# A change to a kernel

A Trainium2 kernel in raw Bass. Each change is traced through the code before it is run; then its result is given, and at the end why.

## The inputs

From the reference program:

~~~python
kernel_name = 'mk_metaformer_d2_conv_nhwc128_r4_13f1d5'
~~~

The reference program's inputs, by name, type and shape:

~~~text
x: float32 [1, 128, 128, 32]
L0_conv_mask: float32 [1, 128, 128]
L0_conv_ln1_w: float32 [32]
L0_conv_ln1_b: float32 [32]
L0_conv_pi_w: float32 [32, 32]
L0_conv_pi_b: float32 [32]
L0_conv_gi_w: float32 [32, 32]
L0_conv_gi_b: float32 [32]
L0_conv_ln2_w: float32 [16]
L0_conv_ln2_b: float32 [16]
L0_conv_po_w: float32 [16, 32]
L0_conv_po_b: float32 [32]
L0_conv_go_w: float32 [16, 32]
L0_conv_go_b: float32 [32]
L0_ffn_W: float32 [32, 32]
L0_ffn_V: float32 [32, 32]
L0_ffn_gamma: float32 [32]
L0_ffn_beta: float32 [32]
L1_conv_mask: float32 [1, 128, 128]
L1_conv_ln_in_w: float32 [32]
L1_conv_ln_in_b: float32 [32]
L1_conv_w_ap: float32 [32, 32]
L1_conv_b_ap: float32 [32]
L1_conv_w_ag: float32 [32, 32]
L1_conv_b_ag: float32 [32]
L1_conv_w_bp: float32 [32, 32]
L1_conv_b_bp: float32 [32]
L1_conv_w_bg: float32 [32, 32]
L1_conv_b_bg: float32 [32]
L1_conv_ln_out_w: float32 [32]
L1_conv_ln_out_b: float32 [32]
L1_conv_w_z: float32 [32, 32]
L1_conv_b_z: float32 [32]
L1_conv_w_g: float32 [32, 32]
L1_conv_b_g: float32 [32]
L1_ffn_router_w: float32 [32, 8]
L1_ffn_router_b: float32 [8]
L1_ffn_expert_w: float32 [8, 32, 32]
L1_ffn_expert_b: float32 [8, 32]
~~~

## The kernel

This version passes the check below. Parts that the changes do not touch are left out, as marked.

~~~python
from contextlib import ExitStack
import concourse.bass as bass
from concourse import mybir
ALU = mybir.AluOpType
ACT = mybir.ActivationFunctionType
AX = mybir.AxisListType
F32 = mybir.dt.float32
BF16 = mybir.dt.bfloat16
I32 = mybir.dt.int32
P = 128
C = 32
# ... lines 12 to 17 stand in the diff
EXPERTS = 8
CHUNK = 16
NCHUNKS = P * P // CHUNK
FIRST = 4
SWEPT = CHUNK - FIRST
EPS_LN = 1e-5
# ... lines 24 to 27 left out
RAW = {"A": (0, 64), "C": (64, 192), "G": (192, 224), "Z": (224, 256), "R": (256, 264),
       "E": (264, 520), "W": (520, 552), "V": (552, 584), "gamma": (584, 585), "beta": (585, 586)}
NRAW = 586
RAW_O = (520, 584)
NROW = 584
LN_OF = {"A": 0, "C": 1, "G": 1, "Z": 2, "R": None, "E": None}
def build(nc, a, out):
    ctx = ExitStack()
    with ctx:
        def sb(name, shape, dt=F32):
            return ctx.enter_context(nc.sbuf_tensor(name, shape, dt))
# ... lines 39 to 41 left out
        centred = sb("centred", [P, P * C])
# ... lines 43 to 47 left out
        xn = sb("xn", [P, 2, GROUP, P])
        xt = sb("xt", [P, 2, GROUP, P])
        sg = sb("sg", [P, 2, BANK])
# ... lines 51 to 56 left out
        rstd = sb("rstd", [P, P])
# ... lines 58 to 62 left out
        xd = gated[:, 0:C, :]
        ident = sb("ident", [P, P])
# ... lines 65 to 67 left out
        rep16 = sb("rep16", [D2, P])
# ... lines 69 to 72 left out
        raw_o = sb("raw_o", [D2 + 1, 2 * C])
        raw_os = sb("raw_os", [D2, 2 * C])
# ... lines 75 to 77 left out
        w_o = sb("w_o", [P, 2, 2 * S, C])
        w_c = sb("w_c", [P, 2, S, 2 * C])
        w_g = sb("w_g", [P, S, C])
        w_z = sb("w_z", [P, S, C])
        w_r = sb("w_r", [P, S, EXPERTS])
        w_e = sb("w_e", [P, S, EXPERTS * C])
        w_b = sb("w_b", [P, S, C])
        v_b = sb("v_b", [P, S, C])
        w_bt = sb("w_bt", [P, P])
        w_bs = sb("w_bs", [P, P])
        v_t = sb("v_t", [P, P])
# ... lines 89 to 94 stand in the diff
        b_rest = sb("b_rest", [P, NROW])
        b_rest2 = sb("b_rest2", [P, NROW])
        rows = sb("rows", [P, NROW], BF16)
        rows_a = sb("rows_a", [P, 2, S, C], BF16)
# ... lines 99 to 114 left out
        def bank(b, n=1):
            return ps[:, b * BANK:(b + n) * BANK]
# ... lines 117 to 123 left out
        consts = sem("consts")
# ... lines 125 to 171 left out
        def chain(eng, ins):
            steps[0] += 1
            ins.then_inc(dve_step, 1)
            eng.wait_ge(dve_step, steps[0])
        class Norm:
            def __init__(self, name, chans, scale, eps):
                self.chans, self.scale, self.eps = chans, scale, eps
                self.meaned = sem(name + "_meaned")
                self.centred = sem(name + "_centred")
# ... lines 181 to 189 left out
        def bcast(v, n):
            return v.unsqueeze(2).to_broadcast([P, v.shape[1], n])
        def norm_dve(dve, nm, src, ready):
            cbuf = centred[:, 0:P * nm.chans]
            sbuf = squares[:, 0:P * nm.chans]
            def second(q):
                dve.wait_ge(nm.squared, q + 1)
                dve.tensor_reduce(var[:, q * QT:(q + 1) * QT], tok(sbuf, q, nm.chans), AX.X,
                                  ALU.add).then_inc(nm.varied, 1)
# ... lines 199 to 208 left out
            dve.wait_ge(nm.centred, QUARTERS - 1)
            q = QUARTERS - 1
            dve.tensor_tensor(tok(cbuf, q, nm.chans), src(q), bcast(mean[:, q * QT:(q + 1) * QT], nm.chans),
                              ALU.subtract).then_inc(nm.centred, 1)
# ... lines 213 to 215 left out
            dve.tensor_scalar(sd[:, :], var[:, :], nm.scale / nm.chans, nm.eps, ALU.mult,
                              ALU.add).then_inc(nm.varied, 1)
# ... lines 218 to 221 left out
            dve.scalar_tensor_tensor(rstd[:, :], newton[:, :], 1.5, rstd2[:, :], ALU.add,
                                     ALU.mult).then_inc(nm.done, 1)
            dve.wait_ge(nm.done, 1)
        def norm_pool(pool, nm, src):
            cbuf = centred[:, 0:P * nm.chans]
            for q in range(QUARTERS - 1):
                pool.wait_ge(nm.meaned, q + 1)
                pool.tensor_tensor(tok(cbuf, q, nm.chans), src(q),
                                   bcast(mean[:, q * QT:(q + 1) * QT], nm.chans),
                                   ALU.subtract).then_inc(nm.centred, 1)
        def norm_act(act, nm, meanwhile=None):
            n = QT * nm.chans
            for q in range(QUARTERS):
                act.wait_ge(nm.centred, q + 1)
# ... lines 236 to 241 left out
        PIECES = ((0, 32), (32, 64), (64, 96), (96, 128))
        LAST = len(PIECES) - 1
        def piece(t, p):
            lo, hi = PIECES[p]
            return t[:, lo:hi]
        def tokens(t, p, chans):
            lo, hi = PIECES[p]
            return t.rearrange("p (j c) -> p j c", c=chans)[:, lo:hi, :]
        def take_mean(dve, nm, src, p, ready, centre=False):
            ready(p)
            chain(dve, dve.tensor_reduce(piece(sums, p), piece(src, p), AX.X, ALU.add))
            dve.tensor_scalar(piece(mean, p), piece(sums, p), 1.0 / nm.chans, None,
                              ALU.mult).then_inc(nm.meaned, 1)
# ... lines 255 to 257 left out
        def take_centre(eng, nm, src, p):
            eng.tensor_tensor(tokens(centred[:, 0:P * nm.chans], p, nm.chans), piece(src, p),
                              bcast(piece(mean, p), nm.chans), ALU.subtract).then_inc(nm.centred, 1)
# ... lines 261 to 263 left out
        def take_square(act, nm, p):
            act.wait_ge(nm.centred, p + 1)
            lo, hi = PIECES[p]
            act.activation(squares[:, lo * nm.chans:hi * nm.chans], centred[:, lo * nm.chans:hi * nm.chans],
                           ACT.Square).then_inc(nm.squared, 1)
        def take_var(dve, nm, p):
# ... lines 270 to 272 left out
            dve.tensor_scalar(piece(sd, p), piece(var, p), nm.scale / nm.chans, nm.eps, ALU.mult,
                              ALU.add).then_inc(nm.varied, 1)
# ... lines 275 to 277 left out
        def take_rstd(dve, nm, p):
# ... lines 279 to 283 left out
            dve.scalar_tensor_tensor(piece(rstd, p), nw, 1.5, r2, ALU.add, ALU.mult).then_inc(nm.done, 1)
        def fused_dve(dve, nm, src, ready, scale, gate, centre=False, meanwhile=None, late=None):
# ... lines 286 to 332 left out
        def fused_pool(pool, nm, src, work):
            pool.wait_ge(nm.centred, 1)
# ... lines 335 to 339 left out
        def fused_act(act, nm, copy, gate, centre=False):
            take_square(act, nm, 0)
            if centre:
                take_square(act, nm, 1)
                take_square(act, nm, 2)
                take_square(act, nm, 3)
                take_root(act, nm, 0)
            else:
                take_root(act, nm, 0)
                take_square(act, nm, 1)
            copy(0, 0, True)
            copy(1, 1, True)
            take_root(act, nm, 1)
            if centre:
                take_root(act, nm, 2)
                take_root(act, nm, 3)
            else:
                take_square(act, nm, 2)
            gate(0, 0, True)
            copy(2, 0, False)
            if not centre:
                take_square(act, nm, 3)
            gate(1, 1, True)
            copy(3, 1, False)
            if not centre:
                take_root(act, nm, 2)
                take_root(act, nm, 3)
            gate(2, 0, False)
            for g in range(4, GROUPS):
                copy(g, g % 2, False)
                gate(g - 1, (g - 1) % 2, False)
            gate(GROUPS - 1, 1, False)
        both = dict(scale=1.0 + EPS_LN, eps=EPS_LN * EPS_C)
        n_a = Norm("na", C, **both)
        n_o = Norm("no", D2, 1.0, EPS_LN)
        n_b = Norm("nb", C, 1.0, EPS_LN)
        n_c = Norm("nc", C, **both)
# ... lines 377 to 381 left out
        class Proj:
            def __init__(self, name):
                self.scaled = sem(name + "_scaled")
                self.turned = sem(name + "_turned")
                self.copied = sem(name + "_copied")
                self.projected = sem(name + "_projected")
                self.gates = sem(name + "_gates")
                self.masked = sem(name + "_masked")
                self.used = sem(name + "_used")
                self.added = sem(name + "_added")
        p_a, p_o, p_b, p_c, p_z, p_d = (Proj(n) for n in ("pa", "po", "pb", "pc", "pz", "pd"))
        def groups(eng, head, tail, last=True):
            head(0, 0, True)
            head(1, 1, True)
            tail(0, 0, True)
            with eng.Fori(1, GROUPS // 2) as it:
                head(2 * it, 0, False)
                tail(2 * it - 1, 1, False)
                head(2 * it + 1, 1, False)
                tail(2 * it, 0, False)
            tail(GROUPS - 1, 1, False)
# ... lines 403 to 423 left out
        def scale_group(dve, pj, width):
            ntok = 16
            def f(g, s, early):
                if not early:
                    dve.wait_ge(pj.turned, g - 1)
                src = centred[:, 0:P * width].rearrange("p (g t c) -> p g t c", t=ntok, c=width)
                r = rstd[:, :].rearrange("p (g t) -> p g t", t=ntok)
                dst = xn[:, s, :, :].rearrange("p a b -> p (a b)")[:, 0:ntok * width]
                rg = r[:, bass.ds(g, 1), :].rearrange("p a t -> p (a t)")
                dve.tensor_tensor(dst.rearrange("p (t c) -> p t c", c=width),
                                  src[:, bass.ds(g, 1), :, :].rearrange("p a t c -> p (a t) c"),
                                  bcast(rg, width), ALU.mult).then_inc(pj.scaled, 1)
            return f
        def turn_group(pe, pj, tiles=GROUP):
            def f(g, s, early):
                pe.wait_ge(pj.scaled, g + 1)
                if not early:
                    pe.wait_ge(pj.copied, g - 1)
                for t in range(tiles):
                    ins = pe.transpose(bank(s)[:, t * P:(t + 1) * P], xn[:, s, t, :], ident[:, :])
                ins.then_inc(pj.turned, 1)
            return f
        def copy_group(act, pj, tiles=GROUP):
            def f(g, s, early):
                act.wait_ge(pj.turned, g + 1)
                if not early:
                    act.wait_ge(pj.projected, g - 1)
                act.activation(xt[:, s, 0:tiles, :].rearrange("p a b -> p (a b)"),
                               bank(s)[:, 0:tiles * P], ACT.Copy).then_inc(pj.copied, 1)
            return f
# ... lines 454 to 488 left out
        def _(sp):
# ... lines 490 to 493 left out
            for dst, src in weights_a()[3:]:
                sp.dma_start(dst, src).then_inc(ld_a, 16)
# ... lines 496 to 498 left out
            for dst, src in weights():
                sp.dma_start(dst, src).then_inc(ld_w, 16)
            sp.dma_start(mask_c[:, :], a["L1_conv_mask"][0]).then_inc(ld_mc, 16)
            for g in range(GROUPS):
                sp.wait_ge(p_d.added, 4 * (g + 1))
                sp.dma_start(out[0, :, 16 * g:16 * g + 16, :], x[:, 16 * g:16 * g + 16, :]).then_inc(stored, 16)
            sp.wait_ge(stored, 16 * GROUPS)
        def split_rows(eng, chained, lo, hi):
            c = slice(lo, hi)
            chained(eng, eng.tensor_copy(b_hi[:, c], b_full[:, c]))
# ... lines 509 to 517 stand in the diff
        @block.gpsimd
        def _(pool):
            psteps = [0]
            def then(eng, ins):
                psteps[0] += 1
                ins.then_inc(pool_step, 1)
                eng.wait_ge(pool_step, psteps[0])
            def select(t, w, op, fill, base, mult, pattern):
                v = t[:, :].rearrange("p (a b) -> p a b", b=w) if w else t[:, :]
                return pool.affine_select(out=v, in_=v, compare_op=op, fill=fill, base=base,
                                          pattern=pattern, channel_multiplier=mult)
            pool.memset(blk4[:, :], 1.0)
            pool.memset(blk8[:, :], 1.0)
            pool.memset(ident[:, :], 0.0)
            pool.memset(rep32[:, :], 0.0)
            then(pool, pool.memset(rep16[:, :], 0.0))
            select(blk4, 0, ALU.is_ge, 0.0, 0, 1, [[-C, S]])
            then(pool, select(blk8, 0, ALU.is_ge, 0.0, 0, 1, [[-D2, 2 * S]]))
            select(blk4, 0, ALU.is_ge, 0.0, C - 1, -1, [[C, S]])
# ... lines 537 to 543 stand in the diff
            pool.wait_ge(ld_m, 16)
            def mask_gated(pj, msk, chans, per):
                def f(g, s, early):
                    n = 16 // per
                    for h in range(per):
                        pool.wait_ge(pj.used, per * g + h + 1)
                        m = msk[:, :].rearrange("p (g k) -> p g k", k=n)[:, bass.ds(per * g + h, 1), :]
                        v = gated[:, 0:chans, :].rearrange("p o (g k) -> p g o k", k=n)
                        v = v[:, bass.ds(per * g + h, 1), :, :].rearrange("p a o k -> p (a o) k")
                        pool.tensor_tensor(v, v, m.to_broadcast([P, chans, n]), ALU.mult).then_inc(pj.masked, 1)
                return f
            fused_pool(pool, n_a, x, mask_gated(p_a, mask_a, C, 1))
            pool.wait_ge(w_kept, 1)
            for h in range(2):
                block_diag(pool, w_o[:, h, :, :], rep_w[:, NRAW + C * h:NRAW + C * (h + 1)], blk8, 2 * S, C)
            split_rows(pool, then, *RAW_O)
# ... lines 560 to 562 left out
            def add_out(pj):
                def f(g, s, early):
                    pool.wait_ge(pj.used, g + 1)
                    v = x[:, :, :].rearrange("p (g t) c -> p g (t c)", t=16)[:, bass.ds(g, 1), :]
                    v = v.rearrange("p a n -> p (a n)")
                    pool.tensor_tensor(v, v, sg[:, s, :], ALU.add).then_inc(pj.added, 1)
                return f
            def mask_and_add(g, s, early):
                pool.wait_ge(p_o.used, g + 1)
                m = mask_a[:, :].rearrange("p (g t) -> p g t", t=16)[:, bass.ds(g, 1), :]
                v = sg[:, s, :].rearrange("p (t o) -> p t o", o=C)
                pool.tensor_tensor(v, v, bcast(m.rearrange("p a t -> p (a t)"), C),
                                   ALU.mult).then_inc(p_o.masked, 1)
                pool.wait_ge(p_o.masked, g + 1)
# ... lines 577 to 592 left out
            def scale_d(p):
                pool.wait_ge(n_d.done, p + 1)
                lo, hi = PIECES[p]
                for g in range(lo // 16, hi // 16):
                    scale_group(pool, p_d, C)(g, g % 2, g < 2)
            pool.wait_ge(n_d.centred, 1)
# ... lines 599 to 603 left out
            def reduce_experts(u, s):
# ... lines 605 to 608 left out
                pool.tensor_tensor(mine[:, :, 0:n, :], mine[:, :, 0:n, :], mine[:, :, n:2 * n, :],
                                   ALU.add).then_inc(halved, 1)
                pool.wait_ge(p_d.used, u + 1)
                for lvl in range(2):
                    pool.wait_ge(halved, 3 * u + lvl + 1)
                    n //= 2
                    pool.tensor_tensor(m[:, :, 0:n, :], m[:, :, 0:n, :], m[:, :, n:2 * n, :],
                                       ALU.add).then_inc(halved, 1)
# ... lines 617 to 619 left out
                pool.tensor_tensor(v, v, m[:, :, 0, :], ALU.add).then_inc(p_d.added, 1)
# ... lines 621 to 625 left out
        def sweep_pe(pe, stepped, state, base, first=False):
            def summed(st, k, b):
                return bank(2 + 2 * st + b)[:, 0:P]
            def step(k, b):
# ... lines 630 to 632 left out
                for st in range(2):
                    pe.wait_ge(state[st], base + k)
                    pe.matmul(summed(st, k, b), v_t[:, :], flat(y_cm, CHUNK * st + k - 1), start=False,
                              stop=True, skip_group_check=True).then_inc(stepped[st], 1)
            if first:
                for st in range(2):
                    pe.matmul(summed(st, FIRST, FIRST % 2), w_bs[:, :], x_cm[:, CHUNK * st + FIRST, :],
                              start=True, stop=True, skip_group_check=True).then_inc(stepped[st], 1)
                begin = FIRST + 1
            else:
                pe.matmul(summed(0, 0, 0), w_bs[:, :], x_cm[:, 0, :], start=True, stop=False,
                          skip_group_check=True)
                pe.matmul(summed(0, 0, 0), v_next[:, :], ends[:, 1:P + 1], start=False, stop=False,
                          skip_group_check=True)
                pe.matmul(summed(0, 0, 0), v_wrap[:, :], ends[:, 0:P], start=False, stop=True,
                          skip_group_check=True).then_inc(stepped[0], 1)
                pe.matmul(summed(1, 0, 0), w_bs[:, :], x_cm[:, CHUNK, :], start=True, stop=False,
                          skip_group_check=True)
                pe.matmul(summed(1, 0, 0), v_t[:, :], ends[:, P + 1:2 * P + 1], start=False, stop=True,
                          skip_group_check=True).then_inc(stepped[1], 1)
# ... lines 653 to 659 left out
        def sweep_act(act, stepped, state, base, first=0):
            for k in range(first, CHUNK):
                for st in range(2):
                    act.wait_ge(stepped[st], base + k + 1)
                    act.activation(y_cm[:, CHUNK * st + k, :], bank(2 + 2 * st + k % 2)[:, 0:P],
                                   ACT.Sigmoid, bias=bn[:, 9:10]).then_inc(state[st], 1)
# ... lines 666 to 671 left out
        def _(pe):
            def repeat(dst, src, lhs, signal=None):
                ins = pe.matmul(dst, lhs, src, start=True, stop=True, skip_group_check=True)
                if signal:
                    ins.then_inc(signal, 1)
            pe.wait_ge(consts, 1)
# ... lines 678 to 681 left out
            pe.wait_ge(a_built, 1)
            def bias_into(b, key, start=True):
                lo, hi = RAW_O if key == "O" else RAW[key]
                r = rows[:, lo:hi]
# ... lines 686 to 712 stand in the diff
                        for t in range(per):
                            n = BANK // per
                            ins = pe.matmul(b[:, t * n:(t + 1) * n], xt[:, s, per * h + t, :], mms,
                                            start=False, stop=(t == per - 1), skip_group_check=True)
                    ins.then_inc(pj.projected, 1)
                return f
            groups(pe, turn_group(pe, p_a),
                   project(p_a, "A", w_a[:, :, :, :].rearrange("p h s c -> p (h s c)"), 2))
            pe.wait_ge(w_scaled, 1)
            pe.wait_ge(p_a.copied, GROUPS)
            repeat(bank(6), raw_s[:, 0:BANK], rep32[:, :])
            repeat(bank(7)[:, 0:NRAW - BANK], raw_s[:, BANK:NRAW], rep32[:, :])
            repeat(bank(7)[:, NRAW - BANK:NRAW - BANK + 2 * C], raw_os[:, :], rep16[:, :])
            repeat(bank(7)[:, 256:256 + 2 * C], raw_o[:, :], lhs_b[0:D2 + 1, 3, :])
            for key in ("C", "G", "Z", "R", "E"):
                lo, hi = RAW[key]
                ln = LN_OF[key]
                repeat(bank(0)[:, lo - 64:hi - 64], raw[:, lo:hi], lhs_b[:, 4 if ln is None else ln, :],
                       w_repeated if key == "E" else None)
            pe.wait_ge(p_a.masked, GROUPS)
            for q in range(4):
                if q == 3:
                    pe.wait_ge(w_kept, 1)
                for t in range(4):
                    ins = pe.transpose(bank((q + 1) % 4)[:, t * P:(t + 1) * P], gated[:, 4 * q + t, :], ident[:, :])
                ins.then_inc(e_turn, 1)
            for d in range(8):
                b = bank(6 + d // 4)
                ins = pe.matmul(b[:, (d % 4) * P:(d % 4 + 1) * P], gated[:, 16 + d, :], gated[:, 24 + d, :],
                                start=True, stop=True, skip_group_check=True)
            pe.wait_ge(e_copy_a, 2)
            pe.wait_ge(e_copy_v, 2)
            for d in range(8):
                b = bank(4 + d // 4)
                ins = pe.matmul(b[:, (d % 4) * P:(d % 4 + 1) * P], gated_t[:, d, :], gated_t[:, 8 + d, :],
# ... lines 748 to 755 stand in the diff
                         ident[:, :]).then_inc(wv_turned, 1)
            pe.wait_ge(wv_kept, 1)
            def wx(g, s, early):
                pe.wait_ge(p_b.copied, g + 1)
                if not early:
                    pe.wait_ge(p_b.used, g - 1)
                v = x_cm.rearrange("p (g t) i -> p g (t i)", t=GROUP)[:, bass.ds(g, 1), :]
                pe.matmul(bank(2 + s), w_bt[:, :], v.rearrange("p a n -> p (a n)"), start=True,
                          stop=True).then_inc(p_b.projected, 1)
            groups(pe, turn_group(pe, p_b), wx)
# ... lines 766 to 785 left out
            pe.transpose(bank(6)[0:1, 0:P], dmax[:, :], ident[:, :]).then_inc(flag_turned, 1)
# ... lines 787 to 796 left out
                for g in (0, 1, 2, 3, 4, 5, 7):
                    turn_y(g).then_inc(y_again, 1)
            turn_y(6).then_inc(y_turn, 1)
            pe.wait_ge(rest_built, 1)
# ... lines 801 to 820 stand in the diff
            def c_products(q):
                b = bank(4 + q % 2)
                pe.wait_ge(f_copy_a, q + 1)
                pe.wait_ge(f_copy_v, q + 1)
                if q >= 2:
                    pe.wait_ge(f_kept, q - 1)
                for t in range(4):
                    ins = pe.matmul(b[:, t * P:(t + 1) * P], gated_t[:, 4 * q + t, :],
                                    gated_t[:, C + 4 * q + t, :], start=True, stop=True, skip_group_check=True)
                ins.then_inc(f_prod, 1)
            for q in range(8):
# ... lines 832 to 834 left out
                for t in range(4):
                    pe.transpose(bank(q % 2)[:, t * P:(t + 1) * P], gated[:, 4 * q + t, :], ident[:, :])
                for t in range(4):
                    ins = pe.transpose(bank(2 + q % 2)[:, t * P:(t + 1) * P], gated[:, C + 4 * q + t, :],
                                       ident[:, :])
# ... lines 840 to 843 left out
            def project_z(g, s, early):
                pe.wait_ge(p_z.copied, g + 1)
                if not early:
                    pe.wait_ge(p_z.used, g - 1)
# ... lines 848 to 852 left out
                ins.then_inc(p_z.projected, 1)
            groups(pe, turn_group(pe, p_z), project_z)
            pe.wait_ge(p_z.used, GROUPS)
            for b in range(2):
                bias_into(bank(2 + b), "R")
            def router(g):
                pe.wait_ge(p_d.copied, g + 1)
                if g == GROUPS - 2:
                    pe.wait_ge(chosen, 2)
                for t in range(GROUP):
# ... lines 863 to 865 left out
                    ins = pe.matmul(bank(2, 2)[:, at:at + n], xd[:, u, :],
                                    w_r[:, :, :].rearrange("p s e -> p (s e)"), start=False, stop=True,
                                    skip_group_check=True)
                if g % 2:
                    ins.then_inc(d_logits, 1)
            turn = turn_group(pe, p_d)
            def experts(u):
# ... lines 873 to 883 stand in the diff
                turn(g, g % 2, g < 2)
                if g:
                    router(g - 1)
                if g == GROUPS - 3:
# ... lines 888 to 893 left out
        def _(act):
            for dst, src in weights_a()[:3]:
                act.dma_start(dst, src).then_inc(ld_a, 16)
            def gates(pj, nbank):
                def f(g, s, early):
                    act.wait_ge(pj.projected, g + 1)
                    if not early:
                        act.wait_ge(gates_free[pj], g - 1)
                    v = bank(2 + 2 * s, 2).rearrange("p (t h n) -> p t h n", h=2, n=nbank)[:, :, 1, :]
# ... lines 903 to 909 stand in the diff
                act.activation(rep_w[:, :], bank(6, 2)[:, 0:NRAW + 2 * C], ACT.Copy)
                act.activation(b_full[:, 520:584], bank(7)[:, 256:320], ACT.Copy)
                act.activation(b_full[:, 64:520], bank(0)[:, 0:456], ACT.Copy).then_inc(w_kept, 1)
            keep_weights()
            for n, q in enumerate((0, 2)):
# ... lines 915 to 921 stand in the diff
                act.activation(v_t[:, :], bank(6)[:, P:2 * P], ACT.Copy)
                act.activation(v_next[:, C:P], bank(6)[:, P:2 * P - C], ACT.Copy)
                act.activation(v_wrap[P - C:P, 0:C], bank(6)[P - C:P, 2 * P - C:2 * P],
                               ACT.Copy).then_inc(wv_kept, 1)
            norm_act(act, n_b, keep_wv)
            def copy_b(g, s, early):
                act.wait_ge(p_b.turned, g + 1)
                v = x_cm.rearrange("p (g t) i -> p g (t i)", t=GROUP)[:, bass.ds(g, 1), :]
                act.activation(v.rearrange("p a n -> p (a n)"), bank(s), ACT.Copy).then_inc(p_b.copied, 1)
# ... lines 931 to 943 left out
            def copy_c(g, s, early):
                act.wait_ge(p_c.turned, g + 1)
                if not early:
                    act.wait_ge(halves, 2 * g - 2)
                act.activation(xt[:, s, :, :].rearrange("p a b -> p (a b)"), bank(s),
                               ACT.Copy).then_inc(p_c.copied, 1)
            def gates_c(g, s, early):
                act.wait_ge(gate_ready, g + 1)
                v = out_gate[:, :, :].rearrange("p (g t) c -> p g (t c)", t=16)[:, bass.ds(g, 1), :]
                act.activation(v.rearrange("p a n -> p (a n)"), bank(6 + s), ACT.Sigmoid)\
                   .then_inc(gate_kept, 1)
                for h in range(2):
# ... lines 956 to 963 stand in the diff
                act.wait_ge(f_prod, q + 1)
                act.activation(prod[:, 4 * P * q:4 * P * (q + 1)], bank(4 + q % 2),
                               ACT.Copy).then_inc(f_kept, 1)
            for q in range(8):
# ... lines 968 to 973 left out
            fused_act(act, n_z, copy_group(act, p_z), nothing)
            def copy_d(g, s, early):
                act.wait_ge(p_d.turned, g + 1)
                v = xd.rearrange("p (g t) i -> p g (t i)", t=GROUP)[:, bass.ds(g, 1), :]
                act.activation(v.rearrange("p a n -> p (a n)"), bank(s), ACT.Copy).then_inc(p_d.copied, 1)
# ... lines 979 to 996 left out
            for g in range(5, GROUPS):
                copy_d(g, g % 2, False)
            for q in range(1, QUARTERS):
                exp_d(q)
# ... lines 1001 to 1012 stand in the diff
                return dve.tensor_scalar(raw_s[:, lo:hi], raw[0:C, lo:hi], lnv[:, 2 * n:2 * n + 1], None,
                                         ALU.mult)
            def x_ready(p):
                dve.wait_ge(ld_x[PIECES[p][0] // QT], 16)
# ... lines 1017 to 1019 left out
            def build_a():
                dve.wait_ge(a_repeated, 2)
                dve.wait_ge(consts, 1)
                for h in range(2):
                    block_diag(dve, w_a[:, h, :, :], bank(6)[:, C * h:C * (h + 1)], blk4, S, C)
                dve.tensor_scalar(avg4[:, :], bank(7)[:, 0:P], 1.0 / S, None, ALU.mult)
                chain(dve, dve.tensor_copy(b_full[:, 0:64], bank(6)[:, 64:128]))
                split_rows(dve, chain, 0, 64)
                dve.tensor_copy(rows_a[:, :, :, :], rows[:, 0:64].rearrange("p (h o) -> p h o", h=2)
                                .unsqueeze(2).to_broadcast([P, 2, S, C])).then_inc(a_built, 1)
            def gate_a(g, s, early):
                dve.wait_ge(p_a.gates, g + 1)
                v = bank(2 + 2 * s, 2).rearrange("p (u h s o) -> p u h s o", u=4, h=2, s=S)[:, :, 0, :, :]
                o = gated[:, 0:C, :].rearrange("p o (g k) -> p g k o", k=16)[:, bass.ds(g, 1), :, :]
                o = o.rearrange("p a (u s) o -> p (a u) s o", s=S)
                dve.tensor_tensor(o, v, sg[:, s, :].rearrange("p (u s o) -> p u s o", u=4, s=S),
                                  ALU.mult).then_inc(p_a.used, 1)
            def scale_rest():
                dve.wait_ge(ld_w, 16 * len(weights()))
                dve.tensor_copy(raw_s[:, 256:NRAW], raw[0:C, 256:NRAW])
                dve.tensor_copy(lhs_b[0:D2, 3, :], lnv[0:D2, 7:8].to_broadcast([D2, P]))
                dve.tensor_scalar(raw_os[:, :], raw_o[0:D2, :], lnv[0:D2, 6:7], None, ALU.mult)
                ln_weights(64, 224, 1)
                ln_weights(224, 256, 2).then_inc(w_scaled, 1)
            fused_dve(dve, n_a, x, x_ready, scale_group(dve, p_a, C), gate_a, meanwhile=build_a,
                      late=scale_rest)
            for n, q in enumerate((1, 3)):
                dve.wait_ge(e_turn, q + 1)
                dve.tensor_copy(gated_t[:, 4 * q:4 * q + 4, :].rearrange("p a b -> p (a b)"),
                                bank((q + 1) % 4)).then_inc(e_copy_v, 1)
            dve.wait_ge(e_prod, 1)
# ... lines 1051 to 1058 stand in the diff
                dve.wait_ge(p_o.added, 2 * (q + 1))
            norm_dve(dve, n_b, x_q, x_added)
            def scale_b(g, s, early):
                if not early:
                    dve.wait_ge(p_b.turned, g - 1)
                src = centred[:, :].rearrange("p (s g t c) -> p g s t c", s=S, t=GROUP, c=C)
                r = rstd[:, :].rearrange("p (s g t) -> p g s t", s=S, t=GROUP)
                src = src[:, bass.ds(g, 1), :, :, :].rearrange("p a s t c -> p (a s) t c")
                r = r[:, bass.ds(g, 1), :, :].rearrange("p a s t -> p (a s) t")
                dve.tensor_tensor(xn[:, s, :, :].rearrange("p t (s c) -> p s t c", s=S), src,
                                  r.unsqueeze(3).to_broadcast([P, S, GROUP, C]), ALU.mult)\
                   .then_inc(p_b.scaled, 1)
            def stats_b(g, s, early):
                dve.wait_ge(p_b.projected, g + 1)
                dve.bn_stats(bst[:, bass.ds(g, 1), :].rearrange("p a n -> p (a n)"), bank(2 + s)).then_inc(p_b.used, 1)
            groups_ahead(dve, scale_b, stats_b)
            dve.wait_ge(w_kept, 1)
            dve.wait_ge(p_b.used, GROUPS)
# ... lines 1077 to 1081 left out
            dve.tensor_tensor(bn[:, 2:3], mv[:, 1:2], bn[:, 1:2], ALU.add).then_inc(bn_dve, 1)
            dve.wait_ge(bn_pe, 2)
            dve.tensor_scalar(bn[:, 3:4], bank(4)[:, 0:1], EPS_LN, None, ALU.add).then_inc(bn_var, 1)
# ... lines 1085 to 1090 left out
            dve.tensor_scalar(diag[:, :], ident[:, :], bn[:, 8:9], None, ALU.mult).then_inc(bn_dve, 1)
# ... lines 1092 to 1118 left out
            def add_y(q):
                dve.wait_ge(y_turn, GROUPS)
                v = ps[:, :].rearrange("p (k s c) -> p s k c", s=S, c=C)[:, q, :, :]
                dve.tensor_tensor(x_q(q), x_q(q), v, ALU.add).then_inc(y_added, 1)
                dve.wait_ge(y_added, q + 1)
            def y_ready(p):
                if p < 2:
                    add_y(p)
# ... lines 1127 to 1138 stand in the diff
                dve.tensor_copy(gated_t[:, C + 4 * q:C + 4 * q + 4, :].rearrange("p a b -> p (a b)"),
                                bank(2 + q % 2)).then_inc(f_copy_v, 1)
            def gate_z(g, s, early):
                dve.wait_ge(p_z.projected, g + 1)
                if not early:
                    dve.wait_ge(p_z.added, g - 1)
                v = out_gate[:, :, :].rearrange("p (g t) c -> p g (t c)", t=16)[:, bass.ds(g, 1), :]
                dve.tensor_tensor(sg[:, s, :], bank(2 + s), v.rearrange("p a n -> p (a n)"),
                                  ALU.mult).then_inc(p_z.used, 1)
            fused_dve(dve, n_z, prod_t, lambda p: dve.wait_ge(f_kept, 8), scale_group(dve, p_z, C), gate_z)
            def z_added(p):
                dve.wait_ge(p_z.added, PIECES[p][1] // 16)
            def mean_d(p):
                take_mean(dve, n_d, x, p, z_added, centre=p == 0)
# ... lines 1153 to 1164 left out
            def choose(q, n):
# ... lines 1166 to 1184 left out
                elif n == 1:
                    ins = dve.tensor_tensor(of(lg), logits, each(0), ALU.subtract)
                elif n == 2:
                    ins = dve.scalar_tensor_tensor(of(eq), of(lg), 0.0, ranks, ALU.is_equal, ALU.mult)
                elif n == 3:
                    ins = dve.tensor_reduce(small(1), of(eq), AX.X, ALU.max)
                elif n == 4:
                    ins = dve.tensor_tensor(of(sel1), of(eq), each(1), ALU.is_equal)
                elif n == 5:
                    ins = dve.scalar_tensor_tensor(of(lg), of(sel1), -2.0, of(pr), ALU.mult, ALU.add)
                elif n == 6:
                    ins = dve.tensor_reduce(small(2), of(lg), AX.X, ALU.max)
                elif n == 7:
                    ins = dve.tensor_tensor(of(eq), of(lg), each(2), ALU.is_equal)
                elif n == 8:
                    ins = dve.tensor_tensor(of(eq), of(eq), ranks, ALU.mult)
                elif n == 9:
                    ins = dve.tensor_reduce(small(3), of(eq), AX.X, ALU.max)
                elif n == 10:
                    ins = dve.tensor_tensor(of(sel2), of(eq), each(3), ALU.is_equal)
# ... lines 1205 to 1208 left out
                elif n == 13:
                    ins = dve.tensor_tensor(of(sel2), of(sel2), of(pr), ALU.mult)
                elif n == 14:
                    ins = dve.tensor_tensor(of(sel1), of(sel1), of(sel2), ALU.add)
                else:
                    ins = dve.tensor_tensor(of(wgt), of(sel1), each(5), ALU.mult)
                ins.then_inc(chosen, 1)
            def weigh(u, s, early):
                dve.wait_ge(p_d.projected, u + 1)
                if not early:
                    dve.wait_ge(p_d.added, u - 1)
# ... lines 1220 to 1225 left out
            def first_sum(u, s):
# ... lines 1227 to 1229 left out
                dve.tensor_tensor(m[:, :, 0:h, :], m[:, :, 0:h, :], m[:, :, h:EXPERTS, :],
                                  ALU.add).then_inc(p_d.used, 1)
# ... lines 1232 to 1272 left out
~~~

## The check

Each version is built for the chip and then run in the instruction-level simulator with its race detector on. The run must end, and the outputs must be finite and agree with the reference within bounds. A version can fail by a data race, a semaphore race, a deadlock, NaN or inf, wrong values, a read of memory that it has not written, or a refusal by the build. The simulator fills memory that was never written with NaN and refuses most reads of bytes that still belong to an earlier tile.

## Change 1, to the kernel above

~~~diff
--- before.py
+++ after.py
@@ -12,6 +12,7 @@
 D2 = C // 2
 S = P // C
 TILES = P // S
+HALF = P // 2
 GROUP = 4
 GROUPS = TILES // GROUP
 BANK = 512
@@ -89,6 +90,8 @@
         v_next = sb("v_next", [P, P])
         v_wrap = sb("v_wrap", [P, P])
         ones_b = sb("ones_b", [P, P], BF16)
+        ones_h = sb("ones_h", [P, P], BF16)
+        third = sb("third", [P, 3])
         b_full = sb("b_full", [P, NROW])
         b_hi = sb("b_hi", [P, NROW], BF16)
         b_mid = sb("b_mid", [P, NROW], BF16)
@@ -509,9 +512,11 @@
             chained(eng, eng.tensor_tensor(b_rest[:, c], b_full[:, c], b_hi[:, c], ALU.subtract))
             chained(eng, eng.tensor_copy(b_mid[:, c], b_rest[:, c]))
             chained(eng, eng.tensor_tensor(b_rest2[:, c], b_rest[:, c], b_mid[:, c], ALU.subtract))
-            chained(eng, eng.tensor_copy(rows[0:1, c], b_hi[0:1, c]))
-            chained(eng, eng.tensor_copy(rows[32:33, c], b_mid[32:33, c]))
-            chained(eng, eng.tensor_copy(rows[64:65, c], b_rest2[64:65, c]))
+            chained(eng, eng.tensor_scalar(rows[:, c], b_hi[:, c], third[:, 0:1], None, ALU.mult))
+            chained(eng, eng.tensor_scalar(b_mid[:, c], b_mid[:, c], third[:, 1:2], None, ALU.mult))
+            chained(eng, eng.tensor_scalar(b_rest2[:, c], b_rest2[:, c], third[:, 2:3], None, ALU.mult))
+            chained(eng, eng.tensor_tensor(rows[:, c], rows[:, c], b_mid[:, c], ALU.add))
+            chained(eng, eng.tensor_tensor(rows[:, c], rows[:, c], b_rest2[:, c], ALU.add))
         def block_diag(eng, dst, src, blk, nb, cols):
             return eng.tensor_tensor(dst, src.unsqueeze(1).to_broadcast([P, nb, cols]),
                                      blk[:, :].unsqueeze(2).to_broadcast([P, nb, cols]), ALU.mult)
@@ -537,7 +542,8 @@
             select(blk8, 0, ALU.is_ge, 0.0, D2 - 1, -1, [[D2, 2 * S]])
             select(ident, 0, ALU.not_equal, 1.0, 0, 1, [[-1, P]])
             select(rep32, C, ALU.not_equal, 1.0, 0, 1, [[0, P // C], [-1, C]])
-            select(rep16, D2, ALU.not_equal, 1.0, 0, 1, [[0, P // D2], [-1, D2]]).then_inc(consts, 1)
+            then(pool, select(rep16, D2, ALU.not_equal, 1.0, 0, 1, [[0, P // D2], [-1, D2]]))
+            pool.tensor_tensor(third[:, :], ident[:, 0:3], ident[:, HALF:HALF + 3], ALU.add).then_inc(consts, 1)
             pool.wait_ge(consts, 1)
             for e in range(EXPERTS):
                 pool.memset(rank[:, e:e + 1], float(EXPERTS - e))
@@ -686,27 +692,35 @@
                 n = hi - lo
                 if key == "A":
                     v = rows_a[:, :, :, :].rearrange("p h s o -> p (h s o)").unsqueeze(1)
-                    pe.matmul(b.rearrange("p (t n) -> p t n", t=2), ones_b[:, :],
+                    pe.matmul(b.rearrange("p (t n) -> p t n", t=2), ones_h[:, :],
                               v.to_broadcast([P, 2, 2 * S * C]), start=True, stop=False,
                               skip_group_check=True)
-                elif key in ("O", "C"):
-                    w = n // 2
-                    k = BANK // n
-                    v = r.rearrange("p (h o) -> p h o", h=2).unsqueeze(2).to_broadcast([P, 2, k, w])
-                    pe.matmul(b.rearrange("p (h s o) -> p h s o", h=2, s=k), ones_b[:, :], v, start=True,
-                              stop=False, skip_group_check=True)
                 else:
                     k = BANK // n
-                    pe.matmul(b.rearrange("p (k o) -> p k o", k=k), ones_b[:, :],
+                    pe.matmul(b.rearrange("p (k o) -> p k o", k=k), ones_h[:, :],
                               r.unsqueeze(1).to_broadcast([P, k, n]), start=True, stop=False,
                               skip_group_check=True)
+            def bias_halves(banks, key):
+                lo, hi = RAW_O if key == "O" else RAW[key]
+                n = hi - lo
+                for r in range(2):
+                    rs = slice(HALF * r, HALF * r + HALF)
+                    if key == "E":
+                        k = BANK // n
+                        v = rows[rs, lo:hi].unsqueeze(1).to_broadcast([HALF, k, n])
+                        d = banks[r].rearrange("p (k o) -> p k o", k=k)
+                    else:
+                        w = n // 2
+                        k = BANK // n
+                        v = rows[rs, lo:hi].rearrange("p (h o) -> p h o", h=2).unsqueeze(2)
+                        v = v.to_broadcast([HALF, 2, k, w])
+                        d = banks[r].rearrange("p (h s o) -> p h s o", h=2, s=k)
+                    pe.matmul(d, ones_b[rs, :], v, start=True, stop=False, skip_group_check=True)
             def project(pj, key, mms, per):
                 def f(g, s, early):
                     pe.wait_ge(pj.copied, g + 1)
                     if not early:
                         pe.wait_ge(pj.used, g - 1)
-                    if s == 1 and key == "O":
-                        pe.wait_ge(n_o.centred, len(PIECES))
                     for h in range(2):
                         b = bank(2 + 2 * s + h)
                         bias_into(b, key)
@@ -748,8 +762,22 @@
                                 start=True, stop=True, skip_group_check=True)
             ins.then_inc(e_prod, 1)
             pe.wait_ge(o_built, 1)
-            groups(pe, turn_group(pe, p_o, 2),
-                   project(p_o, "O", w_o[:, :, :, :].rearrange("p h s c -> p (h s c)"), 1))
+            def project_o(g, s, early):
+                pe.wait_ge(p_o.copied, g + 1)
+                if not early:
+                    pe.wait_ge(p_o.used, g - 1)
+                if s == 1:
+                    pe.wait_ge(n_o.centred, len(PIECES))
+                bias_halves((bank(2 + 2 * s), bank(3 + 2 * s)), "O")
+                for t in range(2):
+                    for r in range(2):
+                        rs = slice(HALF * r, HALF * r + HALF)
+                        d = bank(2 + 2 * s + r)[:, 2 * P * t:2 * P * (t + 1)]
+                        ins = pe.matmul(d.rearrange("p (h n) -> p h n", h=2), xt[rs, s, t, :],
+                                        w_o[rs, :, S * r:S * r + S, :].rearrange("p h s c -> p h (s c)"),
+                                        start=False, stop=(t == 1), skip_group_check=True)
+                ins.then_inc(p_o.projected, 1)
+            groups(pe, turn_group(pe, p_o, 2), project_o)
             pe.wait_ge(wv_built, 1)
             pe.transpose(bank(6)[:, 0:P], w_b[:, :, :].rearrange("p s c -> p (s c)"), ident[:, :])
             pe.transpose(bank(6)[:, P:2 * P], v_b[:, :, :].rearrange("p s c -> p (s c)"),
@@ -801,20 +829,23 @@
             def project_c(g, s, early):
                 pe.wait_ge(p_c.copied, g + 1)
                 bias_into(bank(6 + s), "G")
+                gv = bank(6 + s).rearrange("p (h r t n) -> p h t r n", h=2, r=2, t=2)
                 for t in range(GROUP):
-                    ins = pe.matmul(bank(6 + s)[:, t * P:(t + 1) * P], xt[:, s, t, :],
-                                    w_g[:, :, :].rearrange("p s c -> p (s c)"), start=False,
+                    ins = pe.matmul(gv[:, t // 2, t % 2, :, :], xt[:, s, t, :],
+                                    w_g[:, :, :].rearrange("p (r s) c -> p r (s c)", r=2), start=False,
                                     stop=(t == 3), skip_group_check=True)
                 ins.then_inc(gate_ready, 1)
                 for h in range(2):
                     if not (early and s == 0):
                         pe.wait_ge(p_c.used, 2 * g + h - 1)
+                    bias_halves((bank(2 + 2 * h), bank(3 + 2 * h)), "C")
                     for t in range(2):
-                        b = bank(2 + 2 * h + t)
-                        bias_into(b, "C")
-                        ins = pe.matmul(b, xt[:, s, 2 * h + t, :],
-                                        w_c[:, :, :, :].rearrange("p h s c -> p (h s c)"),
-                                        start=False, stop=True, skip_group_check=True)
+                        for r in range(2):
+                            rs = slice(HALF * r, HALF * r + HALF)
+                            d = bank(2 + 2 * h + r)[:, 2 * P * t:2 * P * (t + 1)]
+                            ins = pe.matmul(d.rearrange("p (h n) -> p h n", h=2), xt[rs, s, 2 * h + t, :],
+                                            w_c[rs, :, 2 * r:2 * r + 2, :].rearrange("p h s c -> p h (s c)"),
+                                            start=False, stop=(t == 1), skip_group_check=True)
                     ins.then_inc(halves, 1)
             groups(pe, turn_group(pe, p_c), project_c)
             pe.wait_ge(p_c.masked, 2 * GROUPS)
@@ -873,11 +904,11 @@
                 s = u % 2
                 if u >= 2:
                     pe.wait_ge(weighed, u - 1)
-                for h in range(2):
-                    b = bank(4 + 2 * s + h)
-                    bias_into(b, "E")
-                    ins = pe.matmul(b, xd[:, u, :],
-                                    w_e[:, :, :].rearrange("p s n -> p (s n)")[:, h * BANK:(h + 1) * BANK],
+                bias_halves((bank(4 + 2 * s), bank(5 + 2 * s)), "E")
+                for r in range(2):
+                    rs = slice(HALF * r, HALF * r + HALF)
+                    ins = pe.matmul(bank(4 + 2 * s + r), xd[rs, u, :],
+                                    w_e[rs, 2 * r:2 * r + 2, :].rearrange("p s n -> p (s n)"),
                                     start=False, stop=True, skip_group_check=True)
                 ins.then_inc(p_d.projected, 1)
             for g in range(GROUPS):
@@ -903,7 +934,14 @@
                     act.activation(sg[:, s, :].rearrange("p (t n) -> p t n", n=nbank), v,
                                    ACT.Sigmoid).then_inc(pj.gates, 1)
                 return f
-            gates_free = {p_a: p_a.used, p_o: p_o.added}
+            def gates_o(g, s, early):
+                act.wait_ge(p_o.projected, g + 1)
+                if not early:
+                    act.wait_ge(p_o.added, g - 1)
+                v = bank(2 + 2 * s, 2).rearrange("p (r t h n) -> p r t h n", r=2, t=2, h=2)[:, :, :, 1, :]
+                act.activation(sg[:, s, :].rearrange("p (t r n) -> p r t n", t=2, r=2), v,
+                               ACT.Sigmoid).then_inc(p_o.gates, 1)
+            gates_free = {p_a: p_a.used}
             fused_act(act, n_a, copy_group(act, p_a), gates(p_a, P))
             def keep_weights():
                 act.wait_ge(w_repeated, 1)
@@ -915,7 +953,7 @@
                 act.wait_ge(e_turn, q + 1)
                 act.activation(gated_t[:, 4 * q:4 * q + 4, :].rearrange("p a b -> p (a b)"),
                                bank(q + 1), ACT.Copy).then_inc(e_copy_a, 1)
-            fused_act(act, n_o, copy_group(act, p_o, 2), gates(p_o, 2 * P), centre=True)
+            fused_act(act, n_o, copy_group(act, p_o, 2), gates_o, centre=True)
             def keep_wv():
                 act.wait_ge(wv_turned, 1)
                 act.activation(w_bt[:, :], bank(6)[:, 0:P], ACT.Copy)
@@ -956,8 +994,8 @@
                     act.wait_ge(halves, 2 * g + h + 1)
                     if not (early and s == 0):
                         act.wait_ge(p_c.used, 2 * g + h - 1)
-                    v = bank(2 + 2 * h, 2).rearrange("p (t h n) -> p t h n", h=2, n=2 * P)[:, :, 0, :]
-                    act.activation(sg[:, h, :].rearrange("p (t n) -> p t n", n=2 * P), v,
+                    v = bank(2 + 2 * h, 2).rearrange("p (t h n) -> p t h n", h=2, n=P)[:, :, 0, :]
+                    act.activation(sg[:, h, :].rearrange("p (t n) -> p t n", n=P), v,
                                    ACT.Sigmoid).then_inc(p_c.gates, 1)
             fused_act(act, n_c, copy_c, gates_c)
             def keep(q):
@@ -1001,12 +1039,13 @@
         @block.vector
         def _(dve):
             dve.memset(ones_b[:, :], 1.0)
-            dve.memset(rows[:, :], 0.0)
+            dve.memset(ones_h[:, :], 0.0)
             dve.memset(v_next[:, :], 0.0)
             dve.memset(v_wrap[:, :], 0.0)
             dve.memset(ends[:, :], 0.0)
             dve.memset(lhs_b[0:C, 4, :], 0.0)
             dve.memset(lhs_b[C:C + 1, :, :], 1.0)
+            dve.memset(ones_h[0:HALF, :], 1.0)
             chain(dve, dve.memset(lhs_b[0:D2 + 1, 3, :], 1.0))
             def ln_weights(lo, hi, n):
                 dve.tensor_copy(lhs_b[0:C, n, :], lnv[:, 2 * n + 1:2 * n + 2].to_broadcast([C, P]))
@@ -1051,8 +1090,8 @@
             t_view = bank(4, 4).rearrange("p (d j) -> p j d", j=P)
             def gate_o(g, s, early):
                 dve.wait_ge(p_o.gates, g + 1)
-                v = bank(2 + 2 * s, 2).rearrange("p (u h n) -> p u h n", u=2, h=2)[:, :, 0, :]
-                w = sg[:, s, :].rearrange("p (u n) -> p u n", u=2)
+                v = bank(2 + 2 * s, 2).rearrange("p (r t h n) -> p r t h n", r=2, t=2, h=2)[:, :, :, 0, :]
+                w = sg[:, s, :].rearrange("p (t r n) -> p r t n", t=2, r=2)
                 dve.tensor_tensor(w, v, w, ALU.mult).then_inc(p_o.used, 1)
             fused_dve(dve, n_o, t_view, lambda p: None, scale_group(dve, p_o, D2), gate_o, centre=True)
             def x_added(q):
@@ -1127,12 +1166,27 @@
             def gate_c(g, s, early):
                 for h in range(2):
                     dve.wait_ge(p_c.gates, 2 * g + h + 1)
-                    v = bank(2 + 2 * h, 2).rearrange("p (u h s o) -> p u h s o", u=2, h=2, s=S)[:, :, 1, :, :]
+                    v = bank(2 + 2 * h, 2).rearrange("p (u h s o) -> p u h s o", u=4, h=2, s=2)[:, :, 1, :, :]
                     o = gated[:, :, :].rearrange("p o (g k) -> p g k o", k=8)[:, bass.ds(2 * g + h, 1), :, :]
-                    o = o.rearrange("p a (u s) o -> p (a u) s o", s=S)
-                    dve.tensor_tensor(o, v, sg[:, h, :].rearrange("p (u s o) -> p u s o", u=2, s=S),
+                    o = o.rearrange("p a (u s) o -> p (a u) s o", s=2)
+                    dve.tensor_tensor(o, v, sg[:, h, :].rearrange("p (u s o) -> p u s o", u=4, s=2),
                                       ALU.mult).then_inc(p_c.used, 1)
-            fused_dve(dve, n_c, x, y_ready, scale_group(dve, p_c, C), gate_c,
+            def scale_c(g, s, early):
+                if not early:
+                    dve.wait_ge(p_c.turned, g - 1)
+                src = centred[:, :].rearrange("p (g t c) -> p g t c", t=16, c=C)[:, bass.ds(g, 1), :, :]
+                src = src.rearrange("p a t c -> p (a t) c")
+                rg = rstd[:, :].rearrange("p (g t) -> p g t", t=16)[:, bass.ds(g, 1), :]
+                rg = rg.rearrange("p a t -> p (a t)")
+                for h in range(2):
+                    dst = xn[:, s, 2 * h:2 * h + 2, :].rearrange("p t (r n) -> p r t n", r=2)
+                    ins = dve.tensor_tensor(dst.rearrange("p r t (s c) -> p r t s c", c=C),
+                                            src[:, 8 * h:8 * h + 8, :]
+                                            .rearrange("p (r t s) c -> p r t s c", r=2, t=2),
+                                            bcast(rg[:, 8 * h:8 * h + 8], C)
+                                            .rearrange("p (r t s) c -> p r t s c", r=2, t=2), ALU.mult)
+                ins.then_inc(p_c.scaled, 1)
+            fused_dve(dve, n_c, x, y_ready, scale_c, gate_c,
                       meanwhile=lambda: (add_y(2), add_y(3)))
             for q in range(8):
                 dve.wait_ge(f_turn, q + 1)
~~~

### Trace

1. Hunks in order.
 - Adds `HALF` = 64.
 - Adds SBUF `ones_h` (256 B per partition) and `third` (12 B). Growth is small, so no sum is needed.
 - `split_rows`: `rows` is now built on 128 partitions through `third`; `b_mid` and `b_rest2` are scaled in place.
 - Pool prologue: `third` from `ident`; the `consts` increment moves to it.
 - `bias_into` uses `ones_h`; the O and C branch goes; `bias_halves` is new and K=64.
 - `project_o` replaces `project` for O: banks 2 to 5.
 - `project_c`: G output permuted in bank 6+s; C in halves, banks 2 to 5.
 - `experts`: halves in banks 4 to 7.
 - `gates_o` and `gates_c`: new PSUM views. `gates_free` loses `p_o`.
 - Vector memsets: `rows` dropped, `ones_h` added twice.
 - `gate_o`, `gate_c`: new views. `scale_c` replaces `scale_group` for C.

2. `third[:, :]` = `ident[:, 0:3]` + `ident[:, 64:67]`. Column 0 is 1 on partitions 0 and 64, column 1 on 1 and 65, column 2 on 2 and 66. `ident` is written by `select(ident, ...)`, and `then(pool, select(rep16...))` waits on a later Pool instruction before the add. Each core runs its share in order and that completion covers all cores, so the read is fed. Vector reads `third` in `build_a` after `dve.wait_ge(consts, 1)`; Pool after `pool.wait_ge(consts, 1)`.

3. `rows`: partition 0 and 64 hold hi, 1 and 65 mid, 2 and 66 the rest, and all others zero. Is the dropped memset missed? `rows[:, c]` is now wholly written by the first `tensor_scalar`. Its input `b_hi[:, c]` comes from `b_full`, which is copied on all 128 partitions. Column ranges 0:64 and 520:584 are printed; the call for 64:520 is left out. Each step is chained, so scaling `b_mid` after `b_rest2` has read it is ordered. The supports are disjoint, so the bf16 adds lose nothing beyond the previous rounding of the rest.

4. Sums: K=64 with `ones_b[rs, :]` gives hi+mid+rest once per half. K=128 with `ones_h` (1 on 0:64, 0 above) also counts once. Key A uses `rows_a`, a copy of `rows`, so it agrees.

5. `ones_h` is written twice on Vector: zero over 128 partitions, then 1.0 on 0:64, with five memsets between and no wait. Is that a write-write race? The Trainium skill's Vector page says a next instruction starts after the pipe empties, yet warns that this is no visibility fence; its measured failures are reads after writes, and one intervening instruction removes them. The reader, PE, is behind `a_built` and later chained waits. A small suspicion remains about the detector, not a finding.

6. Row tiles and banks: the PSUM page of the Trainium skill warns of different row tiles writing one bank. In `project_o`, r=0 writes bank 2+2s and r=1 writes 3+2s, for bias and products alike. In `project_c` the banks are 2+2h+r; in `experts`, 4+2s+r. Each bank keeps one row tile within a phase. Operands of a pair share start partition 0 or 64. No collision here.

7. Waits: `project_o` keeps `p_o.copied`, `p_o.used` and the `n_o.centred` wait for s=1. At g=0 the slot is early, and at g=1 it needs used 0, which is met at once; at g=2 it needs used 1, so `gate_o(0)` has left banks 2 and 3; at g=7 it needs used 6. `gates_o` keeps `p_o.added` g-1. Increments per trip are unchanged: one `projected`, one `gates`, and two `halves` for C. No cycle appears.

8. O products. A tile holds 8 tokens of 16 channels; partitions 64r.. hold tokens 4r to 4r+3. `w_o[rs, :, S * r:S * r + S, :]` is [64, 2, 128]. The destination `bank(2 + 2 * s + r)[:, 2 * P * t:2 * P * (t + 1)]` is seen as (h n), n=128. So columns are: 0:128 t0 h0, 128:256 t0 h1, 256:384 t1 h0, 384:512 t1 h1. The readers' "(r t h n)" views in `gates_o` and `gate_o` match this, and the `sg` order (t r n) gives token 8t+4r+s, which is right.

9. O bias into the same bank: does its layout match? In `bias_halves`, n=64, w=32, k=512//64=8, and `d = banks[r].rearrange("p (h s o) -> p h s o", h=2, s=k)`. The h step is 8*32=256. Columns 0:256 get the h0 bias and 256:512 the h1 bias. That suited one full tile per bank, (h s c). Against step 8, columns 128:256 (t0 h1) receive the h0 bias and columns 256:384 (t1 h0) the h1 bias. Half of every O bank has the wrong bias. The start=True bias covers all 512 columns and the products add to it, so nothing corrects it.

10. C bias: n=128, w=64, k=4, so h steps 256 again. Products: `w_c[rs, :, 2 * r:2 * r + 2, :]` is [64, 2, 128], in (t h n) order with n=128. `gates_c` takes h=0 with n=P and `gate_c` takes h=1 from (u h s o), s=2. Columns 128:256 again want the h1 bias and hold h0's; 256:384 the reverse. The same fault.

11. E bias: k=2 repeats of 256 per bank, and the products are two tokens of 256. The layout agrees. G bias repeats 32 columns, so the permutation (h r t n) does not affect it.

12. `scale_c`: tile 2h+t, half r, holds tokens 8h+4r+2t+s. G in (h r t n) and C in u=(r t), s=2 give the same token. Its operands have four free dims [2,2,2,32]. Taken singly, the output folds to [2,2,64], the source to one run and the broadcast to [8,32], each at most three dims, while the opcode page of the Trainium skill gives `tensor_tensor` three 3-D patterns. Whether the builder folds each alone is not settled by the printed lines; this is a possible refusal.

13. Are the biases nonzero? `repeat(bank(7)[:, 256:256 + 2 * C], raw_o[:, :], lhs_b[0:D2 + 1, 3, :])` forms the normalisation beta through the weights plus a bias row, and three bf16 pieces preserve it. The drawn inputs are left out. With any nonzero, h-dependent bias the values go wrong; zeros would hide it.

14. Weighing: ordering, banks and first writes close. The certain layout fault is the bias of O and C in `bias_halves`, giving finite but wrong gate and value halves. The four-dim `scale_c` and the double memset are lesser possibilities. The forecast is wrong values.

Verdict before the run: it gives wrong values (chance of passing: 17 in 100).

### Result

The version failed with a data race.

~~~text
RaceCondition: Single-core race (core 0)
WRITE(ones_h) without proper synchronization with prior op WRITE(ones_h) which is DVE instruction #2, but this WRITE is only synchronized with DVE instructions through #0.
Prior Instruction I-2591 : DVE Memset out=[dt.uint32@ones_h_set:[[64, 128], [1, 64]]] mode=Const constant=0 
Current Instruction I-2597 : DVE Memset out=[dt.bfloat16@ones_h_set:[[128, 64], [1, 128]]] mode=Const constant=16256 
~~~

## Trying a fix

The message names two Vector memsets of `ones_h`: #2 writes 0 over all partitions, and `dve.memset(ones_h[0:HALF, :], 1.0)` writes partitions 0 to 63 again. The first wait, in `chain`, comes only after the next memset, so the second write knows of completion through #0 alone. Step 5 saw the pair but took intervening memsets for enough. The added second memset sets it off. A repair needs a wait, an explicit drain or disjoint ranges; zeroing only the upper half removes the overlap without a wait. Steps 9 and 10 also hold: `bias_halves` puts h at step 256, while the O and C products put t there. Both product destinations and their four readers move to h-major order, which leaves the single full-bank bias with `start=True` intact.

~~~diff
--- before.py
+++ after.py
@@ -773,6 +773,6 @@
                     for r in range(2):
                         rs = slice(HALF * r, HALF * r + HALF)
-                        d = bank(2 + 2 * s + r)[:, 2 * P * t:2 * P * (t + 1)]
-                        ins = pe.matmul(d.rearrange("p (h n) -> p h n", h=2), xt[rs, s, t, :],
+                        d = bank(2 + 2 * s + r).rearrange("p (h t n) -> p h t n", h=2, t=2)[:, :, t, :]
+                        ins = pe.matmul(d, xt[rs, s, t, :],
                                         w_o[rs, :, S * r:S * r + S, :].rearrange("p h s c -> p h (s c)"),
                                         start=False, stop=(t == 1), skip_group_check=True)
@@ -843,6 +843,6 @@
                         for r in range(2):
                             rs = slice(HALF * r, HALF * r + HALF)
-                            d = bank(2 + 2 * h + r)[:, 2 * P * t:2 * P * (t + 1)]
-                            ins = pe.matmul(d.rearrange("p (h n) -> p h n", h=2), xt[rs, s, 2 * h + t, :],
+                            d = bank(2 + 2 * h + r).rearrange("p (h t n) -> p h t n", h=2, t=2)[:, :, t, :]
+                            ins = pe.matmul(d, xt[rs, s, 2 * h + t, :],
                                             w_c[rs, :, 2 * r:2 * r + 2, :].rearrange("p h s c -> p h (s c)"),
                                             start=False, stop=(t == 1), skip_group_check=True)
@@ -939,5 +939,5 @@
                 if not early:
                     act.wait_ge(p_o.added, g - 1)
-                v = bank(2 + 2 * s, 2).rearrange("p (r t h n) -> p r t h n", r=2, t=2, h=2)[:, :, :, 1, :]
+                v = bank(2 + 2 * s, 2).rearrange("p (r h t n) -> p r h t n", r=2, h=2, t=2)[:, :, 1, :, :]
                 act.activation(sg[:, s, :].rearrange("p (t r n) -> p r t n", t=2, r=2), v,
                                ACT.Sigmoid).then_inc(p_o.gates, 1)
@@ -995,6 +995,6 @@
                     if not (early and s == 0):
                         act.wait_ge(p_c.used, 2 * g + h - 1)
-                    v = bank(2 + 2 * h, 2).rearrange("p (t h n) -> p t h n", h=2, n=P)[:, :, 0, :]
-                    act.activation(sg[:, h, :].rearrange("p (t n) -> p t n", n=P), v,
+                    v = bank(2 + 2 * h, 2).rearrange("p (t h n) -> p t h n", h=2, n=2 * P)[:, :, 0, :]
+                    act.activation(sg[:, h, :].rearrange("p (t n) -> p t n", n=2 * P), v,
                                    ACT.Sigmoid).then_inc(p_c.gates, 1)
             fused_act(act, n_c, copy_c, gates_c)
@@ -1040,5 +1040,5 @@
         def _(dve):
             dve.memset(ones_b[:, :], 1.0)
-            dve.memset(ones_h[:, :], 0.0)
+            dve.memset(ones_h[HALF:P, :], 0.0)
             dve.memset(v_next[:, :], 0.0)
             dve.memset(v_wrap[:, :], 0.0)
@@ -1091,5 +1091,5 @@
             def gate_o(g, s, early):
                 dve.wait_ge(p_o.gates, g + 1)
-                v = bank(2 + 2 * s, 2).rearrange("p (r t h n) -> p r t h n", r=2, t=2, h=2)[:, :, :, 0, :]
+                v = bank(2 + 2 * s, 2).rearrange("p (r h t n) -> p r h t n", r=2, h=2, t=2)[:, :, 0, :, :]
                 w = sg[:, s, :].rearrange("p (t r n) -> p r t n", t=2, r=2)
                 dve.tensor_tensor(w, v, w, ALU.mult).then_inc(p_o.used, 1)
@@ -1167,8 +1167,8 @@
                 for h in range(2):
                     dve.wait_ge(p_c.gates, 2 * g + h + 1)
-                    v = bank(2 + 2 * h, 2).rearrange("p (u h s o) -> p u h s o", u=4, h=2, s=2)[:, :, 1, :, :]
+                    v = bank(2 + 2 * h, 2).rearrange("p (u h s o) -> p u h s o", u=2, h=2, s=S)[:, :, 1, :, :]
                     o = gated[:, :, :].rearrange("p o (g k) -> p g k o", k=8)[:, bass.ds(2 * g + h, 1), :, :]
-                    o = o.rearrange("p a (u s) o -> p (a u) s o", s=2)
-                    dve.tensor_tensor(o, v, sg[:, h, :].rearrange("p (u s o) -> p u s o", u=4, s=2),
+                    o = o.rearrange("p a (u s) o -> p (a u) s o", s=S)
+                    dve.tensor_tensor(o, v, sg[:, h, :].rearrange("p (u s o) -> p u s o", u=2, s=S),
                                       ALU.mult).then_inc(p_c.used, 1)
             def scale_c(g, s, early):
~~~

The two `ones_h` memsets now share no byte and together cover 128 partitions, so that race is closed. With h at step 256 in bias, products and readers, O gives token 8t+4r+s and C gives 8h+4r+2t+s, as before. No wait, count or allocation changes. The new risk is a strided product destination of two free dims, and a mistake in a view. Left-out lines may still hide a race or a full-height use of `ones_b`, but a pass is likely. Chance of passing: 84 in 100.

The patched version passed the check.

The run confirms that the disjoint memsets cure the race with no added wait, and that the h-major layout gives right values; it was not run on a chip. Nothing of the change's row-tile split is given up. The layout hunks were never run apart from the memset edit, so the run does not show that they were needed; that rests on the column arithmetic.

## Why change 1 failed

The message points to the rule: a Vector write over bytes of an earlier Vector write needs a semaphore wait or an explicit drain, and queue order does not count. Before the change `ones_b` had one fill, and Vector's own partial writes into the zeroed `rows` came behind `chain` waits.

A chip would likely keep the right bytes. The Trainium skill's Vector page has the next operation start after the pipe empties, earlier where it is not held, but denies that this is a visibility fence. Its measurements are reads after writes. By that page's model the memset of `lhs_b[C:C + 1, :, :]`, which starts in another quadrant than the memset before it, is held until every earlier Vector instruction has finished, the first fill of `ones_h` included. That makes harm here unlikely, but it rests on a model and not on a measured pair of writes.

The trace in hindsight. Step 5 had the exact pair, "zero over 128 partitions, then 1.0 on 0:64, with five memsets between and no wait", and set it aside as "a small suspicion". It leaned on the pipe drain and on the later reader's waits, which order the read and not the two writes. The sign was in the printed code: `chain` puts a wait after a Vector step that a later one depends on, and the first one comes after the second memset. Step 14's "ordering, banks and first writes close" passed over the doubt of step 5, and its forecast of wrong values ranked the reported fault among the lesser possibilities.

Steps 9 and 10 stand on the arithmetic: the bias steps h by 256 while the products step it by 128. The patched version mends this, but no run shows the wrong values, since the race came first. Step 12's possible refusal did not occur: the build accepted the kernel, since the race was reported in the run.

To carry over. When a constant is built by a full fill and then a partial fill on the same engine, check that the regions are disjoint or that a wait which shows the full fill complete, or an explicit drain, stands between them; under this detector, queue order and intervening instructions do not order two Vector writes.
